# A change to a kernel

A Trainium2 kernel in Tile for eight cores. Each change is traced through the code before it is run; then its result is given, and at the end why.

## The reference

~~~python
import numpy as np
import jax
import jax.numpy as jnp
def _softmax(x, axis=-1):
    return jax.nn.softmax(x, axis=axis)
def _gelu(x):
    return jax.nn.gelu(x, approximate=True)
def _silu(x):
    return jax.nn.silu(x)
def _sigmoid(x):
    return jax.nn.sigmoid(x)
def _layernorm(x, axis=-1, eps=1e-05):
    m = jnp.mean(x, axis=axis, keepdims=True)
    v = jnp.var(x, axis=axis, keepdims=True)
    return (x - m) / jnp.sqrt(v + eps)
def _scatter_add(tgt, idx, src, axis=0):
    return tgt.at[idx].add(src)
def _segment_sum(src, seg, n):
    return jax.ops.segment_sum(src, seg, n)
kernel_name = 'mk_macaron_d1_jaxref_r8_f149ac'
def setup_float32(seed: int=0):
    np.random.seed(seed)
    _w = jnp.asarray
    def _L0_attn_setup():
        import jax, jax.numpy as jnp
        import numpy as np
        H = 512
        D = H // 4
        key = jax.random.key(0)
        k1, k2, k3, k4, k5 = jax.random.split(key, 5)
        x = jax.random.normal(k1, (4, 512, H), dtype=jnp.float32)
        s_in = 1.0 / np.sqrt(H)
        Wqkv = jax.random.normal(k2, (H, 3 * D), dtype=jnp.float32) * s_in
        bqkv = jax.random.normal(k3, (3 * D,), dtype=jnp.float32) * 0.01
        Wo = jax.random.normal(k4, (D, H), dtype=jnp.float32) * (1.0 / np.sqrt(D))
        bo = jax.random.normal(k5, (H,), dtype=jnp.float32) * 0.01
        return {'x': x, 'Wqkv': Wqkv, 'bqkv': bqkv, 'Wo': Wo, 'bo': bo}
    _L0_attn_in = _L0_attn_setup()
    def _L0_ffn_setup():
        import jax, jax.numpy as jnp
        import numpy as np
        TOP_K = 2
        key = jax.random.key(0)
        k0, k1, k2 = jax.random.split(key, 3)
        B, S, D, H, E = (4, 256, 512, 512, 8)
        sc = 1.0 / np.sqrt(D).astype(np.float32)
        x = jax.random.normal(k0, (B, S, D), dtype=jnp.float32)
        W_gate = jax.random.normal(k1, (D, E), dtype=jnp.float32) * sc
        b_gate = jnp.zeros((E,), dtype=jnp.float32)
        W_e = jax.random.normal(k2, (E, D, H), dtype=jnp.float32) * sc
        b_e = jnp.zeros((E, H), dtype=jnp.float32)
        return {'x': x, 'W_gate': W_gate, 'b_gate': b_gate, 'W_e': W_e, 'b_e': b_e}
    _L0_ffn_in = _L0_ffn_setup()
    _d = {'L0_attn_x': _L0_attn_in['x'], 'L0_attn_Wqkv': _L0_attn_in['Wqkv'], 'L0_attn_bqkv': _L0_attn_in['bqkv'], 'L0_attn_Wo': _L0_attn_in['Wo'], 'L0_attn_bo': _L0_attn_in['bo'], 'L0_ffn_W_gate': _L0_ffn_in['W_gate'], 'L0_ffn_b_gate': _L0_ffn_in['b_gate'], 'L0_ffn_W_e': _L0_ffn_in['W_e'], 'L0_ffn_b_e': _L0_ffn_in['b_e']}
    _x0 = _d['L0_attn_x']
    _d['L0_attn_x'] = jax.random.normal(jax.random.fold_in(jax.random.key(0), 1), (4, 256, 512), dtype=_x0.dtype)
    del _x0
    return _d
def reference_float32(L0_attn_x, L0_attn_Wqkv, L0_attn_bqkv, L0_attn_Wo, L0_attn_bo, L0_ffn_W_gate, L0_ffn_b_gate, L0_ffn_W_e, L0_ffn_b_e):
    def _L0_attn_ref(x, Wqkv, bqkv, Wo, bo):
        import jax, jax.numpy as jnp
        import numpy as np
        H = 512
        D = H // 4
        B, S, C = x.shape
        d = C // 4
        qkv = jnp.einsum('bsc,cf->bsf', x, Wqkv) + bqkv
        qkv = qkv.reshape(B, S, 3, d)
        q, k, v = (qkv[:, :, 0], qkv[:, :, 1], qkv[:, :, 2])
        scale = 1.0 / jnp.sqrt(jnp.float32(d)).astype(x.dtype)
        attn = jnp.einsum('bqd,bkd->bqk', q, k) * scale
        attn = jax.nn.softmax(attn, axis=-1)
        out = jnp.einsum('bqk,bkd->bqd', attn, v)
        return jnp.einsum('bqd,dc->bqc', out, Wo) + bo
    def _L0_ffn_ref(x, W_gate, b_gate, W_e, b_e):
        import jax, jax.numpy as jnp
        import numpy as np
        TOP_K = 2
        logits = x @ W_gate + b_gate
        _, top_idx = jax.lax.top_k(logits, TOP_K)
        y_all = jax.nn.relu(jnp.einsum('bsd,edh->bseh', x, W_e) + b_e)
        y = jnp.take_along_axis(y_all, top_idx[..., None], axis=2)
        return y.mean(axis=2)
    x = L0_attn_x
    x = x + 0.5 * _L0_ffn_ref(_layernorm(x, axis=-1), L0_ffn_W_gate, L0_ffn_b_gate, L0_ffn_W_e, L0_ffn_b_e)
    x = x + _L0_attn_ref(_layernorm(x, axis=-1), L0_attn_Wqkv, L0_attn_bqkv, L0_attn_Wo, L0_attn_bo)
    x = x + 0.5 * _L0_ffn_ref(_layernorm(x, axis=-1), L0_ffn_W_gate, L0_ffn_b_gate, L0_ffn_W_e, L0_ffn_b_e)
    return x
_drawn_inputs = setup_float32
def setup_float32(seed=0):
    import zlib
    import numpy as np
    out = dict(_drawn_inputs(seed))
    spreads = {'L0_ffn_b_gate': (0.0, 0.1), 'L0_ffn_b_e': (0.0, 0.1)}
    factors = {'L0_attn_bqkv': 2.964, 'L0_attn_bo': 4.171}
    for name, (base, spread) in spreads.items():
        noise = np.random.default_rng([zlib.crc32(name.encode()), seed]).standard_normal(out[name].shape)
        drawn = base * np.exp(spread * noise) if base else spread * noise
        out[name] = jnp.asarray(drawn.astype(out[name].dtype))
    for name, factor in factors.items():
        out[name] = (out[name] * factor).astype(out[name].dtype)
    return out
def setup_inputs():
    return {k: jnp.asarray(v).astype(jnp.bfloat16) for k, v in setup_float32(0).items()}
def reference(**inputs):
    out = reference_float32(**{k: v.astype(jnp.float32) for k, v in inputs.items()})
    return jax.tree.map(lambda v: v.astype(jnp.bfloat16), out)
~~~

## The kernel

This version passes the check below.

~~~python
import concourse.tile as tile
import concourse.bass as bass
from concourse import mybir
from concourse.masks import make_identity
from concourse.libnrt import PhysicalAddress, get_dma_mask_from_physical, logical_to_physical_core_id
BF = mybir.dt.bfloat16
F32 = mybir.dt.float32
AF = mybir.ActivationFunctionType
OP = mybir.AluOpType
AX = mybir.AxisListType
ENG = mybir.EngineType
EPS = 1e-5
PIECES = ((0, 256), (256, 512))
FULL = (0, 1, 4, 2)
NM = 2
MEXP = (0, 1, 4)
H = 512
QSCALE = 1.0 / (128.0 ** 0.5)
def input_shard_spec():
    return {"L0_attn_x": (("core_a", "core_b"), None, None)}
def phys_of(arm, r):
    lg = arm.logical - arm.logical % 8 + r
    return logical_to_physical_core_id(lg % 128, arm.node_id_4)
def kernel(tc, ins, outs):
    nc = tc.nc
    x = ins["L0_attn_x"]
    we = ins["L0_ffn_W_e"]
    be = ins["L0_ffn_b_e"]
    wg = ins["L0_ffn_W_gate"]
    bg = ins["L0_ffn_b_gate"]
    wqkv = ins["L0_attn_Wqkv"]
    bqkv = ins["L0_attn_bqkv"]
    wo = ins["L0_attn_Wo"]
    bo = ins["L0_attn_bo"]
    out = outs[0].rearrange("b (h p) f -> p (b h) f", p=128)
    def after(dma, inst):
        tc.add_manual_dep(dma.ins, inst.ins.name,
                          mybir.DependencyInfo(mybir.DependencyClass.Sync, mybir.DependencyReason.DATA),
                          reason="keep the DMA engines free for the exchange")
    with tc.sbuf_pool(name="sb", bufs=1) as sb, \
         tc.sbuf_pool(name="rb", bufs=6) as rb, \
         tc.psum_pool(name="pf", bufs=3) as pf, \
         tc.psum_pool(name="pr", bufs=NM) as pr, \
         tc.psum_pool(name="pt", bufs=2) as pt, \
         tc.psum_pool(name="pd", bufs=1) as pd, \
         tc.manual_schedule(engines={ENG.PE, ENG.DVE, ENG.Activation, ENG.SP, ENG.Pool}):
        xall = sb.tile([128, 2, 512], BF, name="xall")
        nc.sync.dma_start(out=xall[:, 0], in_=x[0, 0:128])
        nc.sync.dma_start(out=xall[:, 1], in_=x[0, 128:256])
        ones = sb.tile([128, 512], BF, name="ones")
        nc.vector.memset(ones[:], 1.0)
        par_ac = nc.scalar.snap(nc.scalar.partition_id() % 2)
        par_pl = nc.gpsimd.snap(nc.gpsimd.partition_id() % 2)
        par_dv = nc.vector.snap(nc.vector.partition_id() % 2)
        W = [sb.tile([128, 4, 512], BF, name=f"W{e}") for e in range(8)]
        def wsrc(par, j):
            src = par * 4 + j if j < 4 else (j - 4) + 4 - par * 4
            return we[bass.ds(src, 1)].rearrange("o (k p) h -> p (o k) h", p=128)
        wgs = sb.tile([128, 4, 8], BF, name="wgs")
        nc.sync.dma_start(out=wgs[:], in_=wg.rearrange("(k p) e -> p k e", p=128), allow_slow_non_contiguous=True)
        bgb = sb.tile([128, 8], BF, name="bgb")
        nc.sync.dma_start(out=bgb[:], in_=bg.rearrange("(o e) -> o e", o=1).to_broadcast([128, 8]))
        w0 = wsrc(par_ac, 0)
        nc.scalar.dma_start(out=W[0][:, 0:1], in_=w0[:, 0:1])
        nc.scalar.dma_start(out=W[0][:, 1:4], in_=w0[:, 1:4])
        nc.scalar.preload_act_table_set("natural_log_exp_and_others")
        par_sp = nc.sync.snap(nc.sync.partition_id() % 2)
        wos = sb.tile([128, 512], BF, name="wos")
        br1 = sb.tile([128, 512], BF, name="br1")
        br2 = sb.tile([128, 2, 512], BF, name="br2")
        w1, w2, w3 = (wsrc(par_sp, j) for j in (1, 2, 3))
        nc.sync.dma_start(out=W[1][:, 0:2], in_=w1[:, 0:2])
        nc.sync.dma_start(out=W[1][:, 2:4], in_=w1[:, 2:4])
        nc.sync.dma_start(out=br1[0:128:32, :], in_=be[bass.ds(par_sp * 4, 4)])
        nc.sync.dma_start(out=W[2][:, 0:2], in_=w2[:, 0:2])
        nc.sync.dma_start(out=W[2][:, 2:4], in_=w2[:, 2:4])
        bq = sb.tile([128, 3], BF, name="bq")
        nc.sync.dma_start(out=bq[:], in_=bqkv.rearrange("(j p) -> p j", p=128), allow_slow_non_contiguous=True)
        nc.sync.dma_start(out=W[3][:, 0:2], in_=w3[:, 0:2])
        nc.sync.dma_start(out=wos[:], in_=wo[:, :])
        nc.sync.dma_start(out=W[3][:, 2:4], in_=w3[:, 2:4])
        bob = sb.tile([128, 512], BF, name="bob")
        nc.sync.dma_start(out=bob[:], in_=bo.rearrange("(o f) -> o f", o=1).to_broadcast([128, 512]))
        boT = sb.tile([128, 4], BF, name="boT")
        nc.sync.dma_start(out=boT[:], in_=bo.rearrange("(k p) -> p k", p=128), allow_slow_non_contiguous=True)
        wq = sb.tile([128, 4, 384], BF, name="wq")
        nc.sync.dma_start(out=wq[:], in_=wqkv.rearrange("(k p) f -> p k f", p=128))
        nc.sync.dma_start(out=br2[0:96:32, 0, :], in_=be[bass.ds(par_sp * 4, 3)])
        nc.sync.dma_start(out=br2[96:97, 0, :], in_=be[bass.ds(4 - par_sp * 4, 1)])
        nc.sync.dma_start(out=br2[0:1, 1, :], in_=be[bass.ds(par_sp * 4 + 3, 1)])
        nc.sync.dma_start(out=br2[32:128:32, 1, :], in_=be[bass.ds(5 - par_sp * 4, 3)])
        nc.sync.dma_start(out=W[4][:], in_=wsrc(par_sp, 4))
        ident = sb.tile([128, 128], BF, name="ident")
        make_identity(nc, ident[:])
        cst = sb.tile([128, 2], F32, name="cst")
        nc.gpsimd.memset(cst[:, 0:1], -0.5)
        nc.gpsimd.memset(cst[:, 1:2], 0.5)
        bg4 = sb.tile([128, 8], BF, name="bg4")
        nc.gpsimd.tensor_scalar(bg4[:], bgb[:], 0.25, None, OP.mult)
        recv = sb.tile([128, 512], BF, name="recv")
        kv = sb.tile([128, 2, 128], BF, name="kv")
        kvr = sb.tile([128, 2, 128], BF, name="kvr")
        gat = [sb.tile([128, 8, b - a], BF, name=f"gat{a}") for a, b in PIECES]
        y_part = sb.tile([128, 512], BF, name="y_part")
        Mr = sb.tile([128, 512], BF, name="Mr")
        vwr = sb.tile([128, 512], BF, name="vwr")
        dmy = pd.tile([128, 512], F32, name="dmy", tag="dmy")
        def warm(n, N=512):
            for i in range(n):
                nc.tensor.matmul(dmy[:, 0:N], lhsT=ones[:, 0:128], rhs=ones[:, 0:N], start=True, stop=True)
        def stats(src, tag):
            st = sb.tile([128, 6], F32, name=f"st{tag}")
            mv = sb.tile([128, 2], F32, name=f"mv{tag}")
            nc.vector.bn_stats(st[:], src)
            nc.vector.bn_aggr(mv[:], st[:])
            return mv
        def center(src, mv, tag):
            xc = sb.tile([128, 512], BF, name=f"xc{tag}")
            for h in range(2):
                nc.vector.tensor_scalar(xc[:, 256 * h:256 * h + 256], src[:, 256 * h:256 * h + 256], mv[:, 0:1], None, OP.subtract)
            return xc
        def powers(ss, eps, signs, tag):
            v0 = sb.tile([128, 1], F32, name=f"v0{tag}")
            lv = sb.tile([128, 1], F32, name=f"lv{tag}")
            nc.gpsimd.tensor_scalar(v0[:], ss[:, 0:1], eps, None, OP.add)
            nc.scalar.activation(lv[:], ss[:, 1:2], AF.Ln, bias=v0[:])
            rs = []
            for i in signs:
                rs.append(sb.tile([128, 1], F32, name=f"rs{tag}{len(rs)}"))
                nc.scalar.activation(rs[-1][:], lv[:], AF.Exp, scale=0.5 * i)
            return rs
        def transpose_pe(xc):
            tps = []
            for h in range(2):
                tp = pt.tile([128, 2, 128], BF, name="tp")
                for k in range(2):
                    c = 128 * (2 * h + k)
                    nc.tensor.transpose(tp[:, k], xc[:, c:c + 128], ident[:])
                tps.append(tp)
            return tps
        def evac_T(tps, tag, engines):
            t = [sb.tile([128, 2, 128], BF, name=f"xT{tag}_{h}") for h in range(2)]
            for h in range(2):
                if engines[h] == "v":
                    nc.vector.tensor_copy(t[h][:], tps[h][:])
                else:
                    nc.scalar.copy(t[h][:], tps[h][:])
            return t
        def diag(col, f, tag):
            dg = sb.tile([128, 128], BF, name=f"dg{tag}")
            nc.vector.tensor_scalar(dg[:], ident[:], col, f, OP.mult, OP.mult)
            return dg
        def spread_pe(dg):
            bp = pt.tile([128, 128], F32, name="bp", tag="tp")
            nc.tensor.matmul(bp[:], lhsT=ones[:, 0:128], rhs=dg[:], start=True, stop=True)
            return bp
        def gate_pe(xT):
            lp = pt.tile([128, 8], F32, name="lp", tag="tp")
            for k in range(4):
                nc.tensor.matmul(lp[:], lhsT=xT[k // 2][:, k % 2], rhs=wgs[:, k], start=(k == 0), stop=(k == 3))
            return lp
        def gate_mask(lp, rs, std, tag):
            lg = sb.tile([128, 8], F32, name=f"lg{tag}")
            nc.vector.scalar_tensor_tensor(lg[:], bg4[:], std, lp if tag == "c" else lp[:], OP.mult, OP.add)
            m8 = sb.tile([128, 8], F32, name=f"m8{tag}")
            nc.vector.max(m8[:], lg[:])
            nc.vector.memset(m8[:, 2:8], 3.0e38)
            mr = sb.tile([128, 8], F32, name=f"mr{tag}")
            nc.vector.match_replace(mr[:], m8[:], lg[:], -3.0e38)
            mk = sb.tile([128, 8], F32, name=f"mk{tag}")
            for g in range(2):
                if g == 1 and tag != "c":
                    continue
                off = par_dv * 4 if g == 0 else 4 - par_dv * 4
                nc.vector.tensor_scalar(mk[:, 4 * g:4 * g + 4], mr[:, bass.ds(off, 4)], -1.0e38, rs, OP.is_le, OP.mult)
            return mk
        xsrc = {s: xall[:, bass.ds(par_dv if s == 0 else 1 - par_dv, 1), :].rearrange("p o f -> p (o f)") for s in (0, 1)}
        mv, xc, rs, xT, mk, sT = {}, {}, {}, {}, {}, {}
        sm = {}
        def sums1(s):
            sm[s] = sb.tile([128, 1], F32, name=f"sm{s}")
            xc[s] = sb.tile([128, 512], BF, name=f"xc{s}")
            nc.vector.tensor_scalar(xc[s][:], xsrc[s], 1.0 / H, 0.0, OP.mult, OP.add, accum_out=sm[s][:])
        def center1(s):
            if s not in sm:
                sums1(s)
            for h in range(2):
                cs = slice(256 * h, 256 * h + 256)
                nc.vector.tensor_scalar(xc[s][:, cs], xsrc[s][:, cs], sm[s][:], None, OP.subtract)
        def powers1(s):
            mv[s] = stats(xsrc[s], s)
            ve = sb.tile([128, 1], F32, name=f"ve{s}")
            rs[s] = sb.tile([128, 2], F32, name=f"rs{s}")
            nc.gpsimd.tensor_scalar(ve[:], mv[s][:, 1:2], 16.0, 16.0 * EPS, OP.mult, OP.add)
            nc.gpsimd.tensor_tensor(rs[s][:], ve[:].to_broadcast([128, 2]), cst[:, 0:2], OP.pow)
        units = [(0, 1), (0, 0), (1, 1), (2, 1), (3, 1), (1, 0), (2, 0), (3, 0)]
        psu, done = {}, {}
        def bank(u):
            if u not in psu:
                pool, tag = (pr, "res") if u in (3, 4) else (pd, "dmy") if u == 5 else (pf, "ps")
                psu[u] = pool.tile([128, 512], F32, name="psu", tag=tag)
            return psu[u]
        def halves1():
            if 7 not in psu:
                psu[7] = [pf.tile([128, 512], F32, name="psu", tag="ps"), pr.tile([128, 512], F32, name="psu", tag="res")]
            return [(o, slice(256 * h, 256 * h + 256)) for h, o in enumerate(psu[7])]
        def main1(u, ks=range(4)):
            e, s = units[u]
            if u == 7:
                for o, cs in halves1():
                    for k in ks:
                        nc.tensor.matmul(o[:, cs], lhsT=xT[s][k // 2][:, k % 2], rhs=W[e][:, k, cs], start=False, stop=(k == 3))
                return
            o = bank(u)
            for k in ks:
                done[u] = done.get(u, 0) + 1
                nc.tensor.matmul(o[:], lhsT=xT[s][k // 2][:, k % 2], rhs=W[e][:, k], start=(done[u] == 1), stop=(done[u] == 5))
        def bias1(us):
            for u in us:
                e, s = units[u]
                if u == 7:
                    for o, cs in halves1():
                        nc.tensor.matmul(o[:, cs], lhsT=sT[s][32 * e:32 * e + 1, :], rhs=br1[32 * e:32 * e + 1, cs], start=True, stop=False)
                    continue
                o = bank(u)
                done[u] = done.get(u, 0) + 1
                nc.tensor.matmul(o[:], lhsT=sT[s][32 * e:32 * e + 1, :], rhs=br1[32 * e:32 * e + 1, :], start=(done[u] == 1), stop=(done[u] == 5))
        xr = sb.tile([128, 512], F32, name="xr")
        yacc = sb.tile([128, 512], BF, name="yacc")
        sx = sb.tile([128, 1], F32, name="sx")
        sr = sb.tile([128, 2], F32, name="sr")
        sr6 = sb.tile([128, 1], F32, name="sr6")
        r7 = sb.tile([128, 512], BF, name="r7")
        def evac1(u):
            e, s = units[u]
            if u == 0:
                nc.scalar.activation(yacc[:], psu[u][:], AF.Relu, scale=mk[s][:, e:e + 1])
                return
            if u == 7:
                for h, (o, cs) in enumerate(halves1()):
                    nc.scalar.activation(r7[:, cs], o[:, cs], AF.Relu, scale=mk[s][:, e:e + 1], accum_out=sr[:, h:h + 1])
                return
            r = rb.tile([128, 512], BF, name="r")
            if u == 6:
                nc.scalar.activation(r[:], psu[u][:], AF.Relu, scale=mk[s][:, e:e + 1], accum_out=sr6[:])
                return r
            nc.scalar.activation(r[:], psu[u][:], AF.Relu, scale=mk[s][:, e:e + 1])
            if s == 1:
                nc.vector.tensor_tensor(y_part[:] if u == 4 else yacc[:], yacc[:], r[:], OP.add)
            return r
        def sT_make(dg, tag):
            bp = spread_pe(dg)
            t = sb.tile([128, 128], BF, name=f"sT{tag}")
            nc.scalar.copy(t[:], bp[:])
            return t
        warm(6)
        warm(1, 256)
        center1(1)
        tps1 = transpose_pe(xc[1])
        sums1(0)
        xT[1] = evac_T(tps1, 1, "va")
        center1(0)
        powers1(1)
        powers1(0)
        main1(0, (0,))
        tps0 = transpose_pe(xc[0])
        main1(0, (1, 2, 3))
        xT[0] = evac_T(tps0, 0, "aa")
        dg1 = diag(rs[1][:, 1:2], 0.25, 1)
        main1(1)
        lp1 = gate_pe(xT[1])
        mk[1] = gate_mask(lp1, rs[1][:, 0:1], rs[1][:, 1:2], 1)
        dg0 = diag(rs[0][:, 1:2], 0.25, 0)
        main1(2)
        main1(5, (0,))
        sT[1] = sT_make(dg1, 1)
        lp0 = gate_pe(xT[0])
        mk[0] = gate_mask(lp0, rs[0][:, 0:1], rs[0][:, 1:2], 0)
        main1(5, (1, 2, 3))
        sT[0] = sT_make(dg0, 0)
        bias1([0, 2, 3, 4])
        main1(3)
        main1(4)
        bias1([1, 5, 6, 7])
        wosc = sb.tile([128, 512], BF, name="wosc")
        wom = sb.tile([128, 1], F32, name="wom")
        nc.vector.tensor_scalar(wosc[:], wos[:], 1.0 / H, 0.0, OP.mult, OP.add, accum_out=wom[:])
        bqf = sb.tile([128, 3], F32, name="bqf")
        nc.gpsimd.tensor_copy(bqf[:], bq[:])
        bqb = sb.tile([128, 128], BF, name="bqb")
        nc.gpsimd.tensor_scalar(bqb[:], ones[:, 0:128], bqf[:, 0:1], QSCALE, OP.mult, OP.mult)
        womb = sb.tile([128, 1], BF, name="womb")
        nc.gpsimd.tensor_copy(womb[:], wom[:])
        nc.vector.tensor_scalar(wosc[:], wos[:], wom[:], None, OP.subtract)
        woTp = pt.tile([128, 4, 128], BF, name="woTp", tag="tp")
        for k in range(4):
            nc.tensor.transpose(woTp[:, k], wosc[:, 128 * k:128 * k + 128], ident[:])
        for u in (0, 2, 3, 4):
            evac1(u)
        woT = sb.tile([128, 4, 128], BF, name="woT")
        nc.vector.tensor_copy(woT[:], woTp[:])
        r1 = evac1(1)
        r5 = evac1(5)
        main1(6)
        bsp = pt.tile([128, 4], F32, name="bsp", tag="tp")
        nc.tensor.matmul(bsp[:], lhsT=ones[:, 0:128], rhs=boT[:], start=True, stop=True)
        main1(7)
        bm = sb.tile([128, 1], F32, name="bm")
        bsj = sb.tile([128, 4], F32, name="bsj")
        boTc = sb.tile([128, 4], F32, name="boTc")
        with tc.collective(replica_groups=[list(range(8))], shared_outs=[recv[:], kvr[:], vwr[:], Mr[:]] + [g[:] for g in gat], sems=3 + 2 * len(PIECES)) as cc:
            def pair_send(sem, *pairs):
                for arm in tc.SwitchCoreId([ENG.Pool], n=128):
                    pdst = phys_of(arm, (arm.logical % 8) ^ 1)
                    pa = PhysicalAddress.from_phys(pdst)
                    mask = get_dma_mask_from_physical(arm.pa.phys, pdst)
                    for dst, src in pairs:
                        cc.remote_dma(dst, src, remote_sem=cc.sems[sem], pid=pa.pnc, routing_id=pa.rid, dma_engine_mask=mask)
                    cc.wait_inc(cc.sems[sem], len(pairs) * bin(mask).count("1"), acquire=[dst for dst, src in pairs])
            pair_send(0, (recv[:], y_part[:]))
            nc.vector.tensor_tensor(xr[:], xsrc[0], r1[:], OP.add)
            rr = sb.tile([128, 512], BF, name="rr")
            nc.vector.tensor_tensor(rr[:], recv[:], r5[:], OP.add)
            r6 = evac1(6)
            nc.vector.scalar_tensor_tensor(xr[:], xr[:], 1.0, rr[:], OP.mult, OP.add, accum_out=sx[:])
            evac1(7)
            nc.scalar.activation(bsj[:], bsp[:], AF.Copy, scale=1.0 / H, accum_out=bm[:])
            s67 = sb.tile([128, 1], F32, name="s67")
            nc.gpsimd.tensor_tensor(s67[:], sr[:, 0:1], sr6[:], OP.add)
            sall = sb.tile([128, 1], F32, name="sall")
            m1 = sb.tile([128, 1], F32, name="m1")
            r67 = sb.tile([128, 512], BF, name="r67")
            nc.gpsimd.tensor_tensor(r67[:, 0:256], r6[:, 0:256], r7[:, 0:256], OP.add)
            nc.vector.tensor_scalar(sall[:], sx[:], s67[:], 1.0 / H, OP.add, OP.mult)
            q = nc.vector.tensor_tensor(r67[:, 256:512], r6[:, 256:512], r7[:, 256:512], OP.add)
            nc.vector.tensor_scalar(m1[:], sr[:, 1:2], 1.0 / H, sall[:], OP.mult, OP.add)
            after(nc.sync.dma_start(out=W[5][:], in_=wsrc(par_sp, 5)), q)
            nc.gpsimd.tensor_scalar(boTc[:], boT[:], bm[:], None, OP.subtract)
            Mp = [pr.tile([128, 512], F32, name="res") for e in range(NM)]
            Ms = [sb.tile([128, 512], BF, name=f"M{e}") for e in range(NM)]
            def Mpart(e, *ks):
                for k in ks:
                    nc.tensor.matmul(Mp[e][:], lhsT=woT[:, k], rhs=W[e][:, k], start=(k == 0), stop=(k == 3))
            Mpart(0, 0, 1, 2, 3)
            nc.scalar.copy(Ms[0][:], Mp[0][:])
            xcb = sb.tile([128, 512], BF, name="xcb")
            junk = sb.tile([128, 512], BF, name="junk")
            ss1 = sb.tile([128, 2], F32, name="ss1")
            for h in range(2):
                cs = slice(256 * h, 256 * h + 256)
                nc.vector.scalar_tensor_tensor(xcb[:, cs], xr[:, cs], m1[:], r67[:, cs], OP.subtract, OP.add)
                nc.scalar.activation(junk[:, cs], xcb[:, cs], AF.Square, scale=(1.0 / H) ** 0.5, accum_out=ss1[:, h:h + 1])
            (rsb,) = powers(ss1, EPS, (-1,), "b")
            m1b = sb.tile([128, 1], F32, name="m1b")
            nc.gpsimd.tensor_scalar(m1b[:], bm[:], m1[:], None, OP.add)
            xr7 = sb.tile([128, 512], F32, name="xr7")
            nc.gpsimd.tensor_tensor(xr7[:], xr[:], r67[:], OP.add)
            Mpart(1, 0, 1)
            tps = []
            def Mhalf(h):
                cs = slice(256 * h, 256 * h + 256)
                nc.tensor.matmul(Mp[1][:, cs], lhsT=woT[:, 3], rhs=W[1][:, 3, cs], start=False, stop=(h == 1))
            for h in range(2):
                tp = pt.tile([128, 2, 128], BF, name="tp")
                for k in range(2):
                    c = 128 * (2 * h + k)
                    nc.tensor.transpose(tp[:, k], xcb[:, c:c + 128], ident[:])
                tps.append(tp)
                if h == 0:
                    Mpart(1, 2)
                else:
                    Mhalf(0)
            Gp = pf.tile([128, 8], F32, name="Gp", tag="ps")
            x2T = evac_T(tps, "b", "vv")
            kvq = pf.tile([128, 3, 128], F32, name="kvq", tag="ps")
            kvw = sb.tile([128, 2, 128], F32, name="kvw")
            qw = sb.tile([128, 128], F32, name="qw")
            def qkv(i, c, ks=range(4)):
                for k in ks:
                    nc.tensor.matmul(kvq[:, i], lhsT=wq[:, k, c:c + 128], rhs=x2T[k // 2][:, k % 2], start=(k == 0 and i != 1), stop=(k == 3 and i != 0))
            for ks in ((0, 1), (2, 3)):
                qkv(0, 128, ks)
                qkv(1, 256, ks)
                if ks[0] == 0:
                    Mhalf(1)
                    for k in range(4):
                        nc.tensor.matmul(Gp[:], lhsT=woT[:, k], rhs=wgs[:, k], start=(k == 0), stop=(k == 3))
            xT2 = sb.tile([128, 4, 128], BF, name="xT2")
            def xT2_make(k):
                nc.vector.tensor_scalar(xT2[:, k], x2T[k // 2][:, k % 2], boTc[:, k:k + 1], None, OP.add)
            xT2_make(0)
            xT2_make(1)
            nc.scalar.copy(kvw[:], kvq[:, 0:2])
            nc.scalar.copy(Ms[1][:], Mp[1][:])
            ps2 = {}
            def early(e, *ks, cs=slice(0, 512)):
                if e not in ps2:
                    ps2[e] = pr.tile([128, 512], F32, name="res") if e < NM else pd.tile([128, 512], F32, name="res4", tag="dmy")
                for k in ks:
                    nc.tensor.matmul(ps2[e][:, cs], lhsT=xT2[:, k], rhs=W[e][:, k, cs], start=(k == 0), stop=False)
            early(0, 0)
            early(0, 1, cs=slice(0, 256))
            dgb = diag(rsb[:, 0:1], 1.0, "b")
            rbc = spread_pe(dgb)
            xT2_make(2)
            xT2_make(3)
            early(0, 1, cs=slice(256, 512))
            qkv(2, 0)
            nc.scalar.activation(qw[:], kvq[:, 2], AF.Copy, scale=QSCALE)
            Gs = sb.tile([128, 8], BF, name="Gs")
            nc.scalar.copy(Gs[:], Gp[:])
            early(0, 2, 3)
            nc.vector.tensor_tensor(kv[:], kvw[:], rbc[:].rearrange("p (o k) -> p o k", o=1).to_broadcast([128, 2, 128]), OP.mult)
            pair_send(1, (kvr[:], kv[:]))
            vb = [sb.tile([128, 128], BF, name=f"vb{t}") for t in range(2)]
            nc.vector.tensor_scalar(vb[0][:], kv[:, 1], bqf[:, 2:3], None, OP.add)
            qT = sb.tile([128, 128], BF, name="qT")
            nc.vector.tensor_tensor(qT[:], qw[:], rbc[:], OP.mult)
            vw = [sb.tile([128, 512], BF, name="vw"), vwr]
            vwp = pf.tile([128, 512], F32, name="vwp", tag="ps")
            nc.tensor.matmul(vwp[:], lhsT=vb[0][:], rhs=wosc[:], start=True, stop=True)
            nc.scalar.copy(vw[0][:], vwp[:])
            pair_send(2, (Mr[:], Ms[0][:]), (vwr[:], vw[0][:]))
            Vx = []
            def Vx_make(t):
                tp = pt.tile([128, 128], BF, name="tpV", tag="tp")
                nc.tensor.transpose(tp[:], vb[t][:], ident[:])
                Vx.append(sb.tile([128, 128], BF, name=f"Vx{t}"))
                nc.scalar.copy(Vx[t][:], tp[:])
            sp = pf.tile([128, 256], F32, name="sp", tag="ps")
            for t, src in ((0, kv), (1, kvr)):
                nc.tensor.matmul(sp[:, 128 * t:128 * t + 128], lhsT=qT[:], rhs=src[:, 0], start=True, stop=False)
                nc.tensor.matmul(sp[:, 128 * t:128 * t + 128], lhsT=bqb[:], rhs=src[:, 0], start=False, stop=True)
                if t == 0:
                    Vx_make(0)
            nc.vector.tensor_scalar(vb[1][:], kvr[:, 1], bqf[:, 2:3], None, OP.add)
            nm = sb.tile([128, 1], F32, name="nm")
            smax = nc.vector.tensor_reduce(nm[:], sp[:], AX.X, OP.max, negate=True)
            for j in (6, 7):
                after(nc.sync.dma_start(out=W[j][:], in_=wsrc(par_sp, j)), smax)
            x1c = sb.tile([128, 512], F32, name="x1c")
            def x1c_make(h):
                cs = slice(256 * h, 256 * h + 256)
                nc.vector.scalar_tensor_tensor(x1c[:, cs], xr7[:, cs], m1b[:], bob[:, cs], OP.subtract, OP.add)
            x1c_make(0)
            early(1, 0)
            Vx_make(1)
            P = sb.tile([128, 256], BF, name="P")
            ssum = sb.tile([128, 1], F32, name="ssum")
            nc.scalar.activation(P[:], sp[:], AF.Exp, bias=nm[:], scale=1.0, accum_out=ssum[:])
            early(1, 1, 2, 3)
            PT = []
            for t in range(2):
                tp = pt.tile([128, 128], BF, name="tpP", tag="tp")
                nc.tensor.transpose(tp[:], P[:, 128 * t:128 * t + 128], ident[:])
                PT.append(sb.tile([128, 128], BF, name=f"PT{t}"))
                (nc.scalar.copy if t else nc.vector.tensor_copy)(PT[t][:], tp[:])
            early(4, 0, 1)
            rinv = sb.tile([128, 1], F32, name="rinv")
            nc.vector.reciprocal(rinv[:], ssum[:])
            x1c_make(1)
            Up = pf.tile([128, 128], F32, name="Up", tag="ps")
            oph = [pf.tile([128, 256], F32, name=f"op{h}", tag="ps") for h in range(2)]
            def attend(o, rhs):
                for t in range(2):
                    nc.tensor.matmul(o[:], lhsT=PT[t][:], rhs=rhs[t], start=(t == 0), stop=(t == 1))
            attend(oph[0], [v[:, 0:256] for v in vw])
            attend(Up, [v[:] for v in Vx])
            attend(oph[1], [v[:, 256:512] for v in vw])
            early(4, 2)
            early(4, 3, cs=slice(0, 256))
            Us = sb.tile([128, 128], BF, name="Us")
            nc.scalar.activation(Us[:], Up[:], AF.Copy, scale=rinv[:])
            uTp = pf.tile([128, 128], BF, name="uTp", tag="ps")
            nc.tensor.transpose(uTp[:], Us[:], ident[:])
            uT = sb.tile([128, 128], BF, name="uT")
            xcc = sb.tile([128, 512], BF, name="xcc")
            ss2 = sb.tile([128, 2], F32, name="ss2")
            for h in range(2):
                cs = slice(256 * h, 256 * h + 256)
                nc.vector.scalar_tensor_tensor(xcc[:, cs], oph[h][:], rinv[:], x1c[:, cs], OP.mult, OP.add)
                nc.scalar.activation(junk[:, cs], xcc[:, cs], AF.Square, scale=(16.0 / H) ** 0.5, accum_out=ss2[:, h:h + 1])
            stdc, rsc = powers(ss2, 16.0 * EPS, (1, -1), "c")
            tps = []
            for h in range(2):
                tp = pt.tile([128, 2, 128], BF, name="tp")
                for k in range(2):
                    c = 128 * (2 * h + k)
                    nc.tensor.transpose(tp[:, k], xcc[:, c:c + 128], ident[:])
                tps.append(tp)
                if h == 0:
                    early(4, 3, cs=slice(256, 512))
            x3T = [sb.tile([128, 2, 128], BF, name=f"xTc_{h}") for h in range(2)]
            nc.vector.tensor_copy(uT[:], uTp[:])
            nc.vector.tensor_copy(x3T[0][:], tps[0][:])
            nc.vector.tensor_copy(x3T[1][:], tps[1][:])
            x2 = [sb.tile([128, b - a], F32, name=f"x2{a}") for a, b in PIECES]
            nc.vector.scalar_tensor_tensor(x2[0][:], oph[0][:], rinv[:], x1c[:, 0:256], OP.mult, OP.add)
            nc.scalar.activation(x2[1][:], oph[1][:], AF.Copy, scale=rinv[:])
            nc.gpsimd.tensor_tensor(x2[1][:], x2[1][:], x1c[:, 256:512], OP.add)
            dgc = diag(stdc[:], 0.25, "c")
            rsum2 = sb.tile([128, PIECES[0][1]], BF, name="rsum2")
            rsum = sb.tile([128, 512], BF, name="rsum")
            (a0, b0), (a1, b1) = PIECES
            LAST = (14, 15)
            UNITS = {e: (e, 0, 512) for e in FULL}
            UNITS.update({u: (u, a0, b0) for u in (3, 5, 6, 7)})
            UNITS.update({u: (u - 8, a1, b1) for u in (11, 13, 14, 15)})
            BANKS = {6: (pt, "tp"), 7: (pt, "tp"), 13: (pr, "res"), 14: (pr, "res"), 15: (pd, "dmy")}
            ROWS = {0: (0, 0), 1: (1, 0), 2: (2, 0), 4: (3, 0), 3: (0, 1), 5: (1, 1), 6: (2, 1), 7: (3, 1)}
            def bank2(u):
                if u not in ps2:
                    pool, tag = BANKS.get(u, (pf, "ps"))
                    ps2[u] = pool.tile([128, 512], F32, name="ps2", tag=tag)
                return ps2[u]
            cnt2 = {e: 5 for e in MEXP}
            def add2(u, l, r):
                e, a, b = UNITS[u]
                cnt2[u] = cnt2.get(u, 0) + 1
                nc.tensor.matmul(bank2(u)[:, a:b], lhsT=l, rhs=r, start=(cnt2[u] == 1), stop=(cnt2[u] in (5, 6)))
            def main2(u, ks=range(4)):
                e, a, b = UNITS[u]
                for k in ks:
                    add2(u, x3T[k // 2][:, k % 2], W[e][:, k, a:b])
            def bias2(us):
                for u in us:
                    e, a, b = UNITS[u]
                    i, g = ROWS[e]
                    add2(u, sTc[32 * i:32 * i + 1, :], br2[32 * i:32 * i + 1, g, a:b])
            held = {}
            def evac2(u):
                e, a, b = UNITS[u]
                n = (b - a) // 2
                halves = [(slice(c, c + n), slice(c - a, c - a + n)) for c in (a, a + n)]
                r = rb.tile([128, b - a], BF, name="r" if u in FULL else "r2" if u < 8 else "r3")
                if u == 1:
                    nc.vector.tensor_scalar(r[:], bank2(u)[:], mkc[:, 1:2], 0.0, OP.mult, OP.max)
                    for t in x2:
                        nc.gpsimd.tensor_scalar(t[:], t[:], m2[:], None, OP.add)
                elif u == 2:
                    nc.vector.tensor_scalar(r[:], bank2(u)[:], mkc[:, e:e + 1], 0.0, OP.mult, OP.max)
                elif u in LAST:
                    for cs, rc in halves:
                        nc.scalar.activation(r[:, rc], bank2(u)[:, cs], AF.Relu, scale=mkc[:, e:e + 1])
                else:
                    nc.scalar.activation(r[:], bank2(u)[:, a:b], AF.Relu, scale=mkc[:, e:e + 1])
                if u in FULL:
                    held[u] = r
                    if u == FULL[-1]:
                        f0, f1, f2, f3 = (held[f] for f in FULL)
                        nc.vector.tensor_tensor(f0[:], f0[:], f1[:], OP.add)
                        nc.vector.tensor_tensor(f2[:], f2[:], f3[:], OP.add)
                        for c, d in PIECES:
                            nc.vector.tensor_tensor(rsum[:, c:d], f0[:, c:d], f2[:, c:d], OP.add)
                        for t, c, d in ((0, 0, 128), (0, 128, 256), (1, 0, 256)):
                            o = PIECES[t][0]
                            nc.gpsimd.tensor_tensor(x2[t][:, c:d], x2[t][:, c:d], rsum[:, o + c:o + d], OP.add)
                elif u == 3:
                    held[3] = r
                elif u in (5, 6):
                    nc.vector.tensor_tensor(rsum2[:], held[3][:] if u == 5 else rsum2[:], r[:], OP.add)
                    if u == 6:
                        for cs, rc in halves:
                            nc.vector.tensor_tensor(x2[0][:, rc], x2[0][:, rc], rsum2[:, rc], OP.add)
                elif e == 7:
                    for cs, rc in halves:
                        nc.vector.tensor_tensor(gat[u // 8][:, 0, rc], x2[u // 8][:, rc], r[:, rc], OP.add)
                else:
                    for cs, rc in halves:
                        nc.vector.tensor_tensor(x2[1][:, rc], x2[1][:, rc], r[:, rc], OP.add)
            def collect(p):
                a, b = PIECES[p]
                groups = [(range(0, 1), None)] + [(range(1, 4), 3 + 2 * p), (range(4, 8), 4 + 2 * p)]
                for arm in tc.SwitchCoreId([ENG.Pool, ENG.SP], n=128):
                    r_ = arm.logical % 8
                    p0 = phys_of(arm, 0)
                    for ranks, sem in groups:
                        lo, hi = ranks[0], ranks[-1] + 1
                        if r_ != 0:
                            if r_ in ranks:
                                pa = PhysicalAddress.from_phys(p0)
                                mask = get_dma_mask_from_physical(arm.pa.phys, p0)
                                cc.remote_dma(gat[p][:, r_], gat[p][:, 0], remote_sem=cc.sems[sem], pid=pa.pnc, routing_id=pa.rid, dma_engine_mask=mask)
                        else:
                            tot = sem and sum(bin(get_dma_mask_from_physical(phys_of(arm, q), p0)).count("1") for q in ranks if q)
                            if sem:
                                cc.wait_inc(cc.sems[sem], tot, acquire=[gat[p][:, lo:hi]])
                            nc.sync.dma_start(out=out[:, lo:hi, a:b], in_=gat[p][:, lo:hi])
            def Muse(e):
                nc.tensor.matmul(ps2[e][:], lhsT=uT[:], rhs=Mr[:] if e == 4 else Ms[e][:], start=False, stop=False)
            Muse(0)
            Muse(1)
            lpm = pt.tile([128, 16], F32, name="lpm", tag="tp")
            for k in range(4):
                nc.tensor.matmul(lpm[:, 0:8], lhsT=xT2[:, k], rhs=wgs[:, k], start=(k == 0), stop=False)
            nc.tensor.matmul(lpm[:, 0:8], lhsT=uT[:], rhs=Gs[:], start=False, stop=True)
            nc.tensor.matmul(lpm[:, 8:9], lhsT=uT[:], rhs=womb[:], start=True, stop=True)
            main2(2, (0, 1))
            bpc = spread_pe(dgc)
            Muse(4)
            main2(2, (2,))
            sTc = sb.tile([128, 128], BF, name="sTc")
            nc.scalar.copy(sTc[:], bpc[:])
            mkc = gate_mask(lpm[:, 0:8], rsc[:], stdc[:], "c")
            m2 = sb.tile([128, 1], F32, name="m2")
            nc.vector.tensor_tensor(m2[:], lpm[:, 8:9], m1b[:], OP.add)
            bias2([0, 1, 4, 2])
            main2(2, (3,))
            for u in FULL:
                evac2(u)
            main2(3)
            main2(5)
            bias2([3, 5, 6, 7, 13, 14, 15, 11])
            evac2(3)
            evac2(5)
            for u in (6, 7):
                main2(u)
                evac2(u)
            collect(0)
            for u in (11, 13, 14, 15):
                main2(u)
                evac2(u)
            collect(1)
~~~

## The check

Each version is built for the chip and then run in the instruction-level simulator with its race detector on. The run must end, and the outputs must be finite and agree with the reference within bounds. A version can fail by a data race, a semaphore race, a deadlock, NaN or inf, wrong values, a read of memory that it has not written, or a refusal by the build. The simulator fills memory that was never written with NaN and refuses most reads of bytes that still belong to an earlier tile. Tile gives a tile its slot at its first write; tiles of one tag take their slots in the order in which the code first writes them, while other ready work may be reordered; a deadlock over slots is found when the kernel is built.

## Change 1, to the kernel above

~~~diff
--- before.py
+++ after.py
@@ -97,11 +97,11 @@
         nc.gpsimd.memset(cst[:, 1:2], 0.5)
         bg4 = sb.tile([128, 8], BF, name="bg4")
         nc.gpsimd.tensor_scalar(bg4[:], bgb[:], 0.25, None, OP.mult)
-        recv = sb.tile([128, 512], BF, name="recv")
+        recv = sb.tile([128, 516], BF, name="recv")
         kv = sb.tile([128, 2, 128], BF, name="kv")
         kvr = sb.tile([128, 2, 128], BF, name="kvr")
         gat = [sb.tile([128, 8, b - a], BF, name=f"gat{a}") for a, b in PIECES]
-        y_part = sb.tile([128, 512], BF, name="y_part")
+        y_part = sb.tile([128, 516], BF, name="y_part")
         Mr = sb.tile([128, 512], BF, name="Mr")
         vwr = sb.tile([128, 512], BF, name="vwr")
         dmy = pd.tile([128, 512], F32, name="dmy", tag="dmy")
@@ -228,13 +228,14 @@
         xr = sb.tile([128, 512], F32, name="xr")
         yacc = sb.tile([128, 512], BF, name="yacc")
         sx = sb.tile([128, 1], F32, name="sx")
+        su = sb.tile([128, 6], F32, name="su")
         sr = sb.tile([128, 2], F32, name="sr")
         sr6 = sb.tile([128, 1], F32, name="sr6")
         r7 = sb.tile([128, 512], BF, name="r7")
         def evac1(u):
             e, s = units[u]
             if u == 0:
-                nc.scalar.activation(yacc[:], psu[u][:], AF.Relu, scale=mk[s][:, e:e + 1])
+                nc.scalar.activation(yacc[:], psu[u][:], AF.Relu, scale=mk[s][:, e:e + 1], accum_out=su[:, 0:1])
                 return
             if u == 7:
                 for h, (o, cs) in enumerate(halves1()):
@@ -244,9 +245,18 @@
             if u == 6:
                 nc.scalar.activation(r[:], psu[u][:], AF.Relu, scale=mk[s][:, e:e + 1], accum_out=sr6[:])
                 return r
-            nc.scalar.activation(r[:], psu[u][:], AF.Relu, scale=mk[s][:, e:e + 1])
+            if u == 1:
+                nc.scalar.activation(r[:], psu[u][:], AF.Relu, scale=mk[s][:, e:e + 1])
+            else:
+                nc.scalar.activation(r[:], psu[u][:], AF.Relu, scale=mk[s][:, e:e + 1], accum_out=su[:, u:u + 1])
             if s == 1:
-                nc.vector.tensor_tensor(y_part[:] if u == 4 else yacc[:], yacc[:], r[:], OP.add)
+                if u != 4:
+                    nc.gpsimd.tensor_tensor(su[:, 0:1], su[:, 0:1], su[:, u:u + 1], OP.add)
+                if u >= 3:
+                    c, f = (512, su[:, 0:1]) if u == 3 else (514, su[:, 4:5])
+                    nc.gpsimd.tensor_copy(y_part[:, c:c + 1], f)
+                    nc.gpsimd.tensor_tensor(y_part[:, c + 1:c + 2], f, y_part[:, c:c + 1], OP.subtract)
+                nc.vector.tensor_tensor(y_part[:, 0:512] if u == 4 else yacc[:], yacc[:], r[:], OP.add)
             return r
         def sT_make(dg, tag):
             bp = spread_pe(dg)
@@ -318,22 +328,24 @@
                         cc.remote_dma(dst, src, remote_sem=cc.sems[sem], pid=pa.pnc, routing_id=pa.rid, dma_engine_mask=mask)
                     cc.wait_inc(cc.sems[sem], len(pairs) * bin(mask).count("1"), acquire=[dst for dst, src in pairs])
             pair_send(0, (recv[:], y_part[:]))
-            nc.vector.tensor_tensor(xr[:], xsrc[0], r1[:], OP.add)
+            nc.vector.scalar_tensor_tensor(xr[:], xsrc[0], 1.0, r1[:], OP.mult, OP.add, accum_out=sx[:])
             rr = sb.tile([128, 512], BF, name="rr")
-            nc.vector.tensor_tensor(rr[:], recv[:], r5[:], OP.add)
+            nc.vector.tensor_tensor(rr[:], recv[:, 0:512], r5[:], OP.add)
+            nc.gpsimd.tensor_tensor(sx[:], sx[:], su[:, 5:6], OP.add)
+            sy = sb.tile([128, 2], F32, name="sy")
+            nc.gpsimd.tensor_tensor(sy[:], recv[:, 512:514], recv[:, 514:516], OP.add)
+            nc.gpsimd.tensor_scalar(sx[:], sx[:], sy[:, 0:1], sy[:, 1:2], OP.add, OP.add)
             r6 = evac1(6)
-            nc.vector.scalar_tensor_tensor(xr[:], xr[:], 1.0, rr[:], OP.mult, OP.add, accum_out=sx[:])
+            nc.vector.tensor_tensor(xr[:], xr[:], rr[:], OP.add)
             evac1(7)
             nc.scalar.activation(bsj[:], bsp[:], AF.Copy, scale=1.0 / H, accum_out=bm[:])
-            s67 = sb.tile([128, 1], F32, name="s67")
-            nc.gpsimd.tensor_tensor(s67[:], sr[:, 0:1], sr6[:], OP.add)
-            sall = sb.tile([128, 1], F32, name="sall")
             m1 = sb.tile([128, 1], F32, name="m1")
             r67 = sb.tile([128, 512], BF, name="r67")
-            nc.gpsimd.tensor_tensor(r67[:, 0:256], r6[:, 0:256], r7[:, 0:256], OP.add)
-            nc.vector.tensor_scalar(sall[:], sx[:], s67[:], 1.0 / H, OP.add, OP.mult)
+            nc.gpsimd.tensor_tensor(sx[:], sx[:], sr6[:], OP.add)
+            nc.gpsimd.tensor_scalar(sx[:], sx[:], sr[:, 0:1], 1.0 / H, OP.add, OP.mult)
+            nc.vector.tensor_tensor(r67[:, 0:256], r6[:, 0:256], r7[:, 0:256], OP.add)
+            nc.vector.tensor_scalar(m1[:], sr[:, 1:2], 1.0 / H, sx[:], OP.mult, OP.add)
             q = nc.vector.tensor_tensor(r67[:, 256:512], r6[:, 256:512], r7[:, 256:512], OP.add)
-            nc.vector.tensor_scalar(m1[:], sr[:, 1:2], 1.0 / H, sall[:], OP.mult, OP.add)
             after(nc.sync.dma_start(out=W[5][:], in_=wsrc(par_sp, 5)), q)
             nc.gpsimd.tensor_scalar(boTc[:], boT[:], bm[:], None, OP.subtract)
             Mp = [pr.tile([128, 512], F32, name="res") for e in range(NM)]
~~~

### Trace

1. Hunks in order.
 - `recv` and `y_part` grow from 512 to 516 bf16 columns (1024 to 1032 bytes per partition), bufs=1 pool `sb`.
 - New tile `su` [128, 6] F32; `evac1(0)` gains `accum_out=su[:, 0:1]`.
 - `evac1` for u = 2, 3, 4, 5 gains `accum_out=su[:, u:u + 1]`. For s == 1, Pool adds into `su[:, 0:1]` and writes `y_part` columns 512 to 515. The DVE add for u == 4 targets `y_part[:, 0:512]`.
 - After `pair_send(0, ...)`, `sx` comes from x + r1 and Pool adds `su[:, 5:6]` and the received sums. `sy` is new, `s67` and `sall` are gone, the first half of `r67` moves from Pool to DVE, and `m1` reads `sx`.
 - PSUM banks, pool tags, semaphore indices and the `rb` allocations are not touched.

2. Which units reach the new branches? `units` gives s = 1 to u = 0, 2, 3, 4 and s = 0 to u = 1, 5, 6, 7. The calls run `for u in (0, 2, 3, 4)`, then 1, 5, 6, 7.
 - u = 0: ACT writes `yacc` and su0, then returns.
 - u = 2: ACT writes su2; Pool does su0 += su2; `u >= 3` is false; DVE adds into `yacc`.
 - u = 3: ACT writes su3; Pool does su0 += su3. Then (c, f) = (512, su0), Pool copies it to column 512 and writes su0 minus column 512 into column 513.
 - u = 4: no add into su0; (c, f) = (514, su4), filling columns 514 and 515.
 - u = 5: su5 is written, and s == 0 skips the block.
 Column 1 of `su` is never written. Is it read? The reads are columns 0, 2, 3, 4 and 5 only, so no NaN enters there.

3. Are all bytes of the sent source written? `pair_send(0, (recv[:], y_part[:]))` reads 516 columns. DVE at u = 4 writes 0:512, and Pool writes 512, 513, 514 and 515, all textually before the send. Every byte has a writer.

4. Does the shape change disturb the send? Source and destination are both [128, 516] with contiguous rows. The wait target is `len(pairs) * bin(mask).count("1")`, taken from the mask and not from the width. The engine count comes from `dma_engine_mask=mask`, and the partition count is still 128. `shared_outs` names `recv[:]` whole and the acquire is `recv[:]`, so both cover 516 columns. The rows start on element-aligned addresses. The count stays equal to the increments.

5. Could the DMA read `y_part` before Pool has finished columns 512 to 515? Pool both writes those columns and issues the remote DMA. The skill's GPSIMD page warns that Pool issue order gives no completion, so a completion wait is required. Tile tracks engines and their sequencers as separate processors and derives the edge from overlapping tile accesses. `y_part[:]` overlaps the Pool writes as it overlaps the DVE write, so it generates a wait on both. No raw semaphore replaces these edges, so the question closes on dependency tracking. This is a new kind of edge for this kernel: DMA sources such as `kv` and `gat` come from DVE, and `vw` and `Ms` from ACT.

6. Pool-after-Pool chains: `tensor_copy` to column 512, then the subtract reads it. Both use partitions 0 to 127, so each Q7 core reads only its own 16 partitions, and Tile records the dependence too. `su[:, 0:1]` updated in place is the same. ACT writes of su2 to su5 are disjoint columns; a coarse tracker could only add waits that point backwards in program order.

7. Who writes `recv[:, 512:516]` before `sy` reads it? The peer's remote DMA does, and Pool's `wait_inc` with `acquire` of `recv[:]` stands ahead in Pool's own stream. The DVE read of `recv[:, 0:512]` depends on the same acquire. Nothing rewrites `recv` later. No race.

8. Values. Sender: su0 = S0 + S2 + S3, stored as hi and lo bf16; su4 = S4, likewise. Receiver: `recv[:, 512:514] + recv[:, 514:516]` pairs (hi, lo) with (hi, lo), so sy0 = hi3 + hi4 and sy1 = lo3 + lo4. The two-operation `tensor_scalar` adds both, giving the peer's sum to about 16 bits of mantissa.
 `sx` starts as sum(x + r1); then + S5, + sy0 + sy1, + sr6, then (+ sr[:,0]) * 1/H. `m1` = sr[:,1]/H + sx. Old: (sum(x + r1 + recv + r5) + sr0 + sr6)/H + sr1/H. The terms match one for one: x, r1, r5, the peer's four units, r6 and both halves of r7.

9. Does the mean differ by rounding? The sums now take unrounded fp32 Relu values, while `xr` adds bf16-rounded `yacc`, `y_part` and `rr`. Errors are near 2^-9 relative per element and largely average over 512 columns, far below bf16 output resolution. Tensor `xr` receives x + r1 in F32 and then `rr`, as before. Not a wrong-value source.

10. Is a use of `sx` out of order? DVE writes `sx` by `accum_out` in the first `scalar_tensor_tensor`; the former second accumulation is now a plain `tensor_tensor`, so no later DVE write overwrites Pool's updates. Pool then updates four times, and DVE reads for `m1`.

11. Deadlock with manual order? Pool: su chain, send, wait, sx + su5 (needs DVE's x + r1 and ACT's evac 5), sy, sx, sx + sr6 (needs ACT evac 6), sx with sr0 (ACT evac 7). DVE: x + r1, rr (recv), xr, `r67` first half, m1 (waits for Pool), q. ACT's evac 6 and 7 need PE's `main1` and `mk`, none of which waits for Pool's tail. Each edge points to text written earlier, so there is no cycle. Before the send, Pool needs only ACT's evacuations. The wait for the peer is symmetric, and both cores send before waiting.

12. Legality. Pool touches only SBUF: `su`, `y_part`, `recv`, `sx`, `sy`, `sr`, `sr6`. Pool `tensor_scalar` takes two F32 pointer scalars of one dtype; pointer scalars are otherwise used on Pool in `boTc`. All accumulators are F32. DVE's `scalar_tensor_tensor` has two SBUF inputs starting at partition 0, so no quadrant mismatch arises. `accum_out` on Relu with a pointer scale is the form already used by u == 6.

13. Removed names: `s67` and `sall` have no remaining reader in the printed code. `r67[:, 0:256]` on DVE precedes its readers `xcb` and `xr7`. The `rb` tag "r" still has the same number of first writes.

14. Weighing: the sums account exactly, all sent bytes are written, and semaphore counts are unchanged. The riskiest new access is the remote DMA's read of Pool-written `y_part` columns, closed by `pair_send(0, (recv[:], y_part[:]))` naming the whole tile so Tile orders it after those writes. A smaller doubt is builder acceptance of 1032-byte rows, against which no printed rule stands. The forecast is that the version passes.

Verdict before the run: it passes the check (chance of passing: 86 in 100).

### Result

The version passed the check.

## Why change 1 passed

A near version produced NaN or inf:

~~~text
concourse.bass_interp.WorkerFailure: Worker process crashed during simulation: 1 (exit code 1)
Worker 1 raised bass_rust.NonfiniteError: y_part_181 has 1 nan elements, 0.0015199416342412452%
~~~

From that version to this one:

~~~diff
--- before.py
+++ after.py
@@ -98,9 +98,9 @@
         bg4 = sb.tile([128, 8], BF, name="bg4")
         nc.gpsimd.tensor_scalar(bg4[:], bgb[:], 0.25, None, OP.mult)
-        recv = sb.tile([128, 514], BF, name="recv")
+        recv = sb.tile([128, 516], BF, name="recv")
         kv = sb.tile([128, 2, 128], BF, name="kv")
         kvr = sb.tile([128, 2, 128], BF, name="kvr")
         gat = [sb.tile([128, 8, b - a], BF, name=f"gat{a}") for a, b in PIECES]
-        y_part = sb.tile([128, 514], BF, name="y_part")
+        y_part = sb.tile([128, 516], BF, name="y_part")
         Mr = sb.tile([128, 512], BF, name="Mr")
         vwr = sb.tile([128, 512], BF, name="vwr")
@@ -251,5 +251,10 @@
                 nc.scalar.activation(r[:], psu[u][:], AF.Relu, scale=mk[s][:, e:e + 1], accum_out=su[:, u:u + 1])
             if s == 1:
-                nc.gpsimd.tensor_tensor(y_part[:, 512:514].bitcast(F32) if u == 4 else su[:, 0:1], su[:, 0:1], su[:, u:u + 1], OP.add)
+                if u != 4:
+                    nc.gpsimd.tensor_tensor(su[:, 0:1], su[:, 0:1], su[:, u:u + 1], OP.add)
+                if u >= 3:
+                    c, f = (512, su[:, 0:1]) if u == 3 else (514, su[:, 4:5])
+                    nc.gpsimd.tensor_copy(y_part[:, c:c + 1], f)
+                    nc.gpsimd.tensor_tensor(y_part[:, c + 1:c + 2], f, y_part[:, c:c + 1], OP.subtract)
                 nc.vector.tensor_tensor(y_part[:, 0:512] if u == 4 else yacc[:], yacc[:], r[:], OP.add)
             return r
@@ -328,5 +333,7 @@
             nc.vector.tensor_tensor(rr[:], recv[:, 0:512], r5[:], OP.add)
             nc.gpsimd.tensor_tensor(sx[:], sx[:], su[:, 5:6], OP.add)
-            nc.gpsimd.tensor_tensor(sx[:], sx[:], recv[:, 512:514].bitcast(F32), OP.add)
+            sy = sb.tile([128, 2], F32, name="sy")
+            nc.gpsimd.tensor_tensor(sy[:], recv[:, 512:514], recv[:, 514:516], OP.add)
+            nc.gpsimd.tensor_scalar(sx[:], sx[:], sy[:, 0:1], sy[:, 1:2], OP.add, OP.add)
             r6 = evac1(6)
             nc.vector.tensor_tensor(xr[:], xr[:], rr[:], OP.add)
~~~

The change sends a partial row sum beside the data in `y_part`, a BF tile, and the easiest place to break is how an fp32 sum is stored there. The near version wrote it with `y_part[:, 512:514].bitcast(F32)`. The low 16 bits of an fp32 number are arbitrary mantissa bits. Read as bf16 they are NaN when the exponent field is all ones and the fraction is not zero.

The message names `y_part_181` with 1 nan element at 0.00151994%. That is 1 of 128 × 514 = 65,792 elements, so the read was judged as bf16, the dtype of the view `y_part[:]` through which the send reads the tile, extra columns included. The element count comes from the message; the simulator tests most operands that are read, in the dtype of their view. Likely one partition's sum had such a low half; the message names no instruction.

The passing version stores numbers: `nc.gpsimd.tensor_copy(y_part[:, c:c + 1], f)` gives a rounded bf16, and the `OP.subtract` line stores the remainder, also bf16. Both are finite for a finite sum.

Columns 512 and 513 hold S0 + S2 + S3, and 514 and 515 hold S4. The receiver adds `recv[:, 512:514]` to `recv[:, 514:516]` and then both columns of `sy`, so all four parts arrive once. A copy moves bits whatever they spell, so the near version would likely be sound on a chip (not run).

The trace in hindsight. The forecast was right, but the real risk was never raised. Step 8 traces the hi and lo values correctly without asking why they are not packed fp32 bits.

Step 7 is false: `wait_inc` "stands ahead in Pool's own stream". By default it executes nothing there; the reads of `recv` wait because `recv` is in `acquire=`. Step 11 repeats this with "su chain, send, wait".

Step 11 is also false in "Before the send, Pool needs only ACT's evacuations". The copy to `womb` reads `wom`, which DVE writes, and the send reads DVE's `y_part[:, 0:512]`. No cycle follows.

Step 9 is too broad in "The sums now take unrounded fp32 Relu values". That holds for units 0 and 2 to 7, but unit 1 has no `accum_out`: its values enter `sx` through `r1`, which is already rounded to bf16.

The pass settles step 14's doubt about 1032-byte rows for build and simulator.

To carry over. When side values are packed into spare columns of a tile, check that every element is finite in the dtype of each view through which it is read; fp32 bits bitcast into a bf16 tile can spell a NaN to this simulator when a DMA or an instruction reads them as bf16.
